# A change to a kernel

A Trainium2 kernel in raw Bass. Each change is traced through the code before it is run; then its result is given, and at the end why.

## The inputs

From the reference program:

~~~python
kernel_name = 'mk_xattn_ffn_d2_seqx_r4_b799e8'
~~~

The reference program's inputs, by name, type and shape:

~~~text
x: float32 [8, 256, 256]
ctx_1024: float32 [8, 256, 256]
mask_BxSxS2_bk1: bool [8, 256, 256]
L0_xattn_Wq: float32 [256, 256]
L0_xattn_bq: float32 [256]
L0_xattn_Wk: float32 [256, 256]
L0_xattn_bk: float32 [256]
L0_xattn_Wv: float32 [256, 256]
L0_xattn_bv: float32 [256]
L0_xattn_Wo: float32 [256, 256]
L0_xattn_bo: float32 [256]
L0_ffn_w_gate: float32 [704, 256]
L0_ffn_w_up: float32 [704, 256]
L0_ffn_w_down: float32 [256, 704]
L1_xattn_W_Q: float32 [256, 1024]
L1_xattn_W_K: float32 [256, 1024]
L1_xattn_W_V: float32 [256, 1024]
L1_xattn_W_O: float32 [1024, 256]
L1_ffn_w1: float32 [256, 1024]
L1_ffn_b1: float32 [1024]
L1_ffn_w2: float32 [1024, 256]
L1_ffn_b2: float32 [256]
~~~

## The kernel

This version passes the check below. Parts that the changes do not touch are left out, as marked.

~~~python
from contextlib import ExitStack
import concourse.bass as bass
from concourse import mybir
F32 = mybir.dt.float32
U8 = mybir.dt.uint8
I32 = mybir.dt.int32
ALU = mybir.AluOpType
ACT = mybir.ActivationFunctionType
AX_X = mybir.AxisListType.X
P = 128
BATCH, SEQ, DM = 8, 256, 256
GROUP = 512
TILES = GROUP // P
GROUPS = BATCH * SEQ // GROUP
KC = DM // P
HEADS = 16
DK0, DK1 = 16, 64
PAD0 = 32
QUADS = HEADS * PAD0 // P
PAIRS = HEADS * DK1 // P
UNITS = HEADS * (GROUP // SEQ)
FF0, FF1 = 704, 1024
FC0 = -(-FF0 // P)
FC1 = FF1 // P
BLOCK = 16
LN_EPS = 1e-5
CLIP = 1e-12
MASKED = -1.0e30
FIX = 1.5 * 2.0 ** 15
STEP = 0.25
KNOT = 1.5 * 2.0 ** 21
DOWN = STEP / 2 - 2.0 ** -9
EXPONENT = 0x7F800000
GRID = 1.5 * 2.0 ** 22
TIES_DOWN = 1.0 + 2.0 ** -21
PRING, TRING = 5, 3
LEAD = 3
GELUS = 5
AHEAD, BEHIND = 2, 2
FINISH_AT = range(8, 8 + 4 * TILES, 4)
VALUES_AT = (1, TILES)
HALF_FF = FF0 // 2
PIECE = 384
PIECES_FIRST, PIECE_EVERY = 5, 3
class Jobs:
    def __init__(self):
        self.turns = [0] * 8
        self.place = {}
    def add(self, key, bank):
        self.place[key] = (bank, self.turns[bank])
        self.turns[bank] += 1
class Pass:
    def __init__(self, jobs, ahead, again, turn):
        self.jobs, self.ahead, self.again, self.turn = jobs, ahead, again, turn
    def count(self, key, done):
        bank, n = self.jobs.place[key]
        return self.turn * self.again[bank] + (self.ahead[bank] + n + done)
def jobs_layer0(with_last_layer):
    jobs = Jobs()
    for m in range(QUADS):
        jobs.add(("k0", m), 4 + m)
    for t in range(TILES):
        jobs.add(("v0", t), t)
    for c in range(KC):
        jobs.add(("xT0", c), 6 + c)
    if with_last_layer:
        jobs_last_hidden(jobs)
    for m in range(QUADS):
        jobs.add(("q0", m), m)
    if with_last_layer:
        jobs_last_out(jobs)
    for i in range(UNITS):
        jobs.add(("s0", i), i % 4)
        jobs.add(("t0", i), 4 + i % 2)
    for q in range(QUADS):
        jobs.add(("pv0", q), 6 + q % 2)
    for q in range(QUADS):
        jobs.add(("sum0", q), q)
    for t in range(TILES):
        jobs.add(("o0", t), 4 + t)
    return jobs
def jobs_last_hidden(jobs):
    for c in range(KC):
        jobs.add(("xT3", c), 4 + c)
    for m in range(FC1):
        jobs.add(("f", m), m % 4)
def jobs_last_out(jobs):
    for t in range(TILES):
        jobs.add(("o2", t), 4 + t)
def jobs_weights(weight_jobs):
    jobs = Jobs()
    for n in range(len(weight_jobs)):
        jobs.add(("w", n), n % 8)
    return jobs
def jobs_middle():
    jobs = Jobs()
    for m in range(PAIRS):
        jobs.add(("k1", m), m)
    for c in range(KC):
        jobs.add(("xT1", c), 4 + c)
    for t in range(TILES + 2):
        if t < TILES:
            for n in range(4):
                jobs.add(("gu", t, n), n)
        if t in VALUES_AT:
            for n in range(2):
                jobs.add(("v1", VALUES_AT.index(t), n), (6, 0)[VALUES_AT.index(t)] + n)
        if 1 <= t <= TILES:
            for n in range(2):
                jobs.add(("hT", t - 1, n), 4 + n)
        if t >= 2:
            jobs.add(("d", t - 2), 6 + t % 2)
    for t in range(len(VALUES_AT), TILES):
        for n in range(2):
            jobs.add(("v1", t, n), (2 * t - 2 + n) % 4)
    for c in range(KC):
        jobs.add(("xT2", c), 4 + c)
    for m in range(PAIRS):
        jobs.add(("q1", m), (m + 2) % 8)
    for i in range(UNITS):
        jobs.add(("s1", i), i % 4)
        jobs.add(("t1", i), 4 + i % 2)
    for p in range(PAIRS):
        jobs.add(("pv1", p), 6 + p % 2)
    for t in range(TILES):
        jobs.add(("o1", t), t)
    return jobs
def jobs_last_layer():
    jobs = Jobs()
    jobs_last_hidden(jobs)
    jobs_last_out(jobs)
    return jobs
def unit0(i):
    return i // 8, i // 4 % 2, i % 4
def unit1(i):
    return i // 4, i // 2 % 2, i % 2
def xattn_ffn_twice(nc, x, ctxT, mask, wq0, bq0, wk0, bk0, wv0, bv0, wo0, wgate, wup, wdown,
                    wq1, wk1, wv1, wo1, w1, b1, w2, b2, ident, spread, out):
    up_blocks = [(w, r, c) for w in range(2) for r in range(FC0) for c in range(KC)]
    down_blocks = [(2, r, c) for r in range(KC) for c in range(FC0)]
    weight_blocks = up_blocks + down_blocks
    weight_jobs = [weight_blocks[n:n + 4] for n in range(0, len(weight_blocks), 4)]
    opening, weights, middle, crossing, closing = (
        jobs_layer0(False), jobs_weights(weight_jobs), jobs_middle(), jobs_layer0(True), jobs_last_layer())
    nothing = [0] * 8
    before_loop = [a + b for a, b in zip(opening.turns, weights.turns)]
    before_last = [a + b for a, b in zip(before_loop, middle.turns)]
    in_turn = [a + b for a, b in zip(middle.turns, crossing.turns)]
    def opening_pass():
        return Pass(opening, nothing, nothing, 0)
    def weights_pass():
        return Pass(weights, opening.turns, nothing, 0)
    def middle_pass(g):
        return Pass(middle, before_loop, in_turn, g)
    def crossing_pass(g):
        return Pass(crossing, before_last, in_turn, g)
    def closing_pass():
        return Pass(closing, before_last, in_turn, GROUPS - 1)
    with ExitStack() as ctx:
        def sb(name, shape, dt=F32):
            return ctx.enter_context(nc.sbuf_tensor(name, shape, dt))
        def sem(name):
            return ctx.enter_context(nc.semaphore(name))
        bank = [ctx.enter_context(nc.psum_tensor(f"bank{b}", [P, 512], F32)) for b in range(8)]
        wq0_s, wk0_s = sb("wq0_s", [P, KC, QUADS * P]), sb("wk0_s", [P, KC, QUADS * P])
        wv0_s, wo0_s = sb("wv0_s", [P, KC, DM]), sb("wo0_s", [P, QUADS, DM])
        wgu_s = sb("wgu_s", [P, KC, 2, FF0])
        wd_s = sb("wd_s", [P, FC0, DM])
        wq1_s, wk1_s, wv1_s = (sb(n, [P, KC, HEADS * DK1]) for n in ("wq1_s", "wk1_s", "wv1_s"))
        wo1_s = sb("wo1_s", [P, PAIRS, DM])
        w1_s, w2_s = sb("w1_s", [P, KC, FF1]), sb("w2_s", [P, FC1, DM])
        bq0_s, bk0_s, b1_s = sb("bq0_s", [P, QUADS]), sb("bk0_s", [P, QUADS]), sb("b1_s", [P, FC1])
        bv0_s, b2_s = sb("bv0_s", [P, DM]), sb("b2_s", [P, DM])
        ident_s, spread_s = sb("ident_s", [P, P]), sb("spread_s", [P, P])
        holder = sb("holder", [P, 1 + UNITS])
        minus_half = sb("minus_half", [P, TILES])
        gelu_bias = sb("gelu_bias", [P, 3])
        x_s, ctxT_s = sb("x_s", [P, TILES, DM]), sb("ctxT_s", [P, KC, GROUP])
        mask_s, maskbias = sb("mask_s", [P, 4, SEQ // 4], I32), sb("maskbias", [P, 4, SEQ])
        res_a, res_b = sb("res_a", [P, TILES, DM]), sb("res_b", [P, TILES, DM])
        xn, xnT = sb("xn", [P, TILES, DM]), sb("xnT", [P, KC, GROUP])
        ffn_out = sb("ffn_out", [P, TILES, DM])
        stats, moments = sb("stats", [P, TILES, 6]), sb("moments", [P, TILES, 2])
        var_eps, rstd = sb("var_eps", [P, TILES]), sb("rstd", [P, TILES])
        v0 = sb("v0", [P, TILES, HEADS, PAD0])
        big_q, big_k, big_v, big_c = (sb(n, [P, 8, GROUP]) for n in ("big_q", "big_k", "big_v", "big_c"))
        ring = sb("ring", [P, PRING + TRING, 2 * SEQ])
        row_max, row_sum, row_inv = (sb(n, [P, UNITS, 2]) for n in ("row_max", "row_sum", "row_inv"))
        block_max, scale, inv_scale = (sb(n, [P, TILES * DM // BLOCK]) for n in ("block_max", "scale", "inv_scale"))
        xn0 = res_a
        k0, q0 = big_k[:, 0:QUADS, :], big_k[:, QUADS:2 * QUADS, :]
        c0raw, c0 = big_c[:, 0:QUADS, :], big_c[:, QUADS:2 * QUADS, :]
        q1, k1, c1 = big_q, big_k, big_c
        v1 = big_v[:, :, :].rearrange("p (t n) c -> p t (n c)", t=TILES)
        hT = big_c[:, 0:FC0, :]
        yT = big_q
        gelu_buf = [big[:, 4 * n:4 * n + 4, :] for big, n in ((big_v, 0), (big_v, 1), (big_c, 0), (big_c, 1), (ring, 0))]
        xn0T = ring[:, 4:4 + KC, :]
        probs = [ring[:, n, :].rearrange("p (a k) -> p a k", a=2) for n in range(PRING)]
        probsT = [ring[:, PRING + n, :].rearrange("p (a q) -> p a q", a=2) for n in range(TRING)]
        flat_ring = ring[:, :, :].rearrange("p n c -> p (n c)")
        fp4_temps = flat_ring[:, 0:1024], flat_ring[:, 1024:2048]
        hid = [flat_ring[:, 2048 + n * FC0 * P:2048 + (n + 1) * FC0 * P] for n in range(2)]
        gate_raw = big_q[:, :, :].rearrange("p a b -> p (a b)")[:, 0:FC0 * DM].rearrange("p (r k) -> p r k", k=DM)
        up_raw = big_q[:, :, :].rearrange("p a b -> p (a b)")[:, FC0 * DM:2 * FC0 * DM].rearrange("p (r k) -> p r k", k=DM)
        down_raw = big_v[:, 0:3, :].rearrange("p a b -> p (a b)").rearrange("p (r k) -> p r k", r=KC)
        weight_pieces = [raw.rearrange("p r k -> p (r k)")[:, n:n + PIECE] for raw in (gate_raw, up_raw) for n in range(0, FC0 * DM, PIECE)]
        weight_pieces += [down_raw[:, r, n * HALF_FF:(n + 1) * HALF_FF] for r in range(KC) for n in range(2)]
        def piece(n):
            cols = weight_pieces[n].shape[-1]
            blocks, of = cols // BLOCK, n % 2 * (PIECE // BLOCK)
            return (weight_pieces[n].rearrange("p (b e) -> p b e", e=BLOCK), scale[:, of:of + blocks], inv_scale[:, of:of + blocks],
                    big_v[:, 3 + n % 2, 0:cols], big_v[:, 5 + n % 2, 0:cols])
        keys_loaded, values_loaded, queries_loaded = sem("keys_loaded"), sem("values_loaded"), sem("queries_loaded")
        rest_loaded, fp4_loaded, l1_loaded = sem("rest_loaded"), sem("fp4_loaded"), sem("l1_loaded")
        x_loaded, ctx_loaded, mask_loaded = sem("x_loaded"), sem("ctx_loaded"), sem("mask_loaded")
        stored, out_free = sem("stored"), sem("out_free")
        consts_set, fp4_cleared = sem("consts_set"), sem("fp4_cleared")
        bq0_scaled, wscale, wnormal, wstep, wquant = sem("bq0_scaled"), sem("wscale"), sem("wnormal"), sem("wstep"), sem("wquant")
        filled = [sem(f"filled{b}") for b in range(8)]
        drained = [sem(f"drained{b}") for b in range(8)]
        ln_stats, ln_moments, ln_var, ln_rstd, xn_ready = (sem(n) for n in ("ln_stats", "ln_moments", "ln_var", "ln_rstd", "xn_ready"))
        quant = sem("quant")
        max0, inv0, clipped0 = sem("max0"), sem("inv0"), sem("clipped0")
        bias_ready, exp1, inv1, norm1_dve, norm1_pool = (sem(n) for n in ("bias_ready", "exp1", "inv1", "norm1_dve", "norm1_pool"))
        silu_ready, hid_ready = sem("silu_ready"), sem("hid_ready")
        g_knot, g_line, g_low, g_high, g_relu, g_diff, y_ready = (sem(n) for n in ("g_knot", "g_line", "g_low", "g_high", "g_relu", "g_diff", "y_ready"))
        o_bias, o_round, out_ready = sem("o_bias"), sem("o_round"), sem("out_ready")
        def is_filled(at, key):
            return filled[at.jobs.place[key][0]], at.count(key, 1)
        def is_drained(at, key):
            return drained[at.jobs.place[key][0]], at.count(key, 1)
        def psum(at, key):
            return bank[at.jobs.place[key][0]]
        def fill(at, key):
            return filled[at.jobs.place[key][0]]
        def drain(at, key):
            return drained[at.jobs.place[key][0]]
        x_d = x.rearrange("(g t p) d -> g p t d", p=P, t=TILES)
        out_d = out.rearrange("(g t p) d -> g t p d", p=P, t=TILES)
        ctxT_d = ctxT.rearrange("(c p) (g n) -> g p c n", p=P, n=GROUP)
        mask_d = mask.rearrange("(g b) (a p) k -> g p (b a) k", b=2, p=P)
        block = ctx.enter_context(nc.Block())
        @block.sync
        def _(sp):
            def load_group(g):
                sp.dma_start(x_s[:], x_d[bass.ds(g, 1)].rearrange("a p t d -> p (a t) d")).then_inc(x_loaded, 16)
            def load_ctx(g):
                src = ctxT_d[bass.ds(g, 1)].rearrange("a p c n -> p (a c) n")
                sp.dma_start(ctxT_s[:], src).then_inc(ctx_loaded, 16)
            def load_mask(g):
                src = mask_d[bass.ds(g, 1)].rearrange("a p m k -> p (a m) k")
                sp.dma_start(mask_s[:], src).then_inc(mask_loaded, 16)
            def store_group(g):
                for t in range(TILES):
                    sp.wait_ge(out_ready, g * TILES + t + 1)
                    dst = out_d[bass.ds(g, 1), t].rearrange("a p d -> p (a d)")
                    sp.dma_start(dst, res_b[:, t, :]).then_inc(stored, 16)
                sp.wait_ge(stored, g * (16 * TILES) + 16 * TILES)
                sp.sem_inc(out_free, 1)
# ... lines 261 to 290 left out
            def ln_power(n):
                pool.wait_ge(ln_var, n + 1)
                pool.tensor_tensor(rstd[:], var_eps[:], minus_half[:], ALU.pow).then_inc(ln_rstd, 1)
            def mask_to_bias():
                pool.tensor_scalar(maskbias[:], mask_s[:].bitcast(U8), MASKED, None, ALU.mult).then_inc(bias_ready, 1)
            def normalize_second_heads(g):
                for i in range(UNITS):
                    if unit1(i)[2] == 1:
                        pool.wait_ge(inv1, g * UNITS + i + 1)
                        for a in range(2):
                            ins = pool.tensor_tensor(probs[i % PRING][:, a, :], probs[i % PRING][:, a, :],
                                                     row_inv[:, i, a:a + 1].to_broadcast([P, SEQ]), ALU.mult)
                        ins.then_inc(norm1_pool, 1)
            def gelu_difference(g, m, buf):
                pool.wait_ge(g_high, g * FC1 + m + 1)
                pool.tensor_tensor(buf[:, 2, :], buf[:, 3, :], buf[:, 2, :], ALU.subtract).then_inc(g_diff, 1)
            def gelu_finish(g, m, buf):
                pool.wait_ge(g_relu, g * FC1 + m + 1)
                pool.wait_ge(g_line, g * (3 * FC1) + 3 * m + 3)
                pool.tensor_tensor(yT[:, m, :], buf[:, 1, :], buf[:, 0, :], ALU.add).then_inc(y_ready, 1)
            def gelu(g):
                for m in range(FC1 + 1):
                    if m < FC1:
                        gelu_difference(g, m, gelu_buf[m % GELUS])
                    if m >= 1:
                        gelu_finish(g, m - 1, gelu_buf[(m - 1) % GELUS])
            def normalize_piece(n):
                src, sc, inv, val, pw = piece(n)
                pool.wait_ge(wscale, 4 * n + 4)
                pool.tensor_tensor(val.rearrange("p (b e) -> p b e", e=BLOCK), src, inv.unsqueeze(2).to_broadcast(list(src.shape)),
                                   ALU.mult).then_inc(wnormal, 1)
            def round_piece(n):
                src, sc, inv, val, pw = piece(n)
                pool.wait_ge(wstep, 2 * n + 2)
                pool.tensor_tensor(val, val, pw, ALU.add).then_inc(wquant, 1)
                pool.wait_ge(wquant, 3 * n + 1)
                pool.tensor_tensor(val, val, pw, ALU.subtract).then_inc(wquant, 1)
                pool.wait_ge(wquant, 3 * n + 2)
                pool.tensor_tensor(src, val.rearrange("p (b e) -> p b e", e=BLOCK), sc.unsqueeze(2).to_broadcast(list(src.shape)),
                                   ALU.mult).then_inc(wquant, 1)
# ... lines 331 to 355 left out
            def columns_first(w):
                return w.rearrange("(c p) n -> p c n", p=P)
# ... lines 358 to 381 left out
            def evacuate_xT(at, s, dst):
                for c in range(KC):
                    key = (f"xT{s}", c)
                    act.wait_ge(*is_filled(at, key))
                    act.activation(dst[:, c, :], psum(at, key)[:], ACT.Copy).then_inc(drain(at, key), 1)
            def evacuate_probsT(at, s, u):
                key = (f"t{s}", u)
                act.wait_ge(*is_filled(at, key))
                act.activation(probsT[u % TRING][:, :, :].rearrange("p a q -> p (a q)"), psum(at, key)[:], ACT.Copy).then_inc(drain(at, key), 1)
            def hidden(at, m, buf):
                act.wait_ge(*is_filled(at, ("f", m)))
                act.activation(buf[:, 0, :], psum(at, ("f", m))[:], ACT.Identity, bias=b1_s[:, m:m + 1]).then_inc(drain(at, ("f", m)), 1)
            def gelu_ends(g, m, buf):
                act.wait_ge(g_knot, g * (4 * FC1) + 4 * m + 4)
                act.activation(buf[:, 3, :], buf[:, 2, :], ACT.Gelu, bias=gelu_bias[:, 0:1]).then_inc(g_low, 1)
                act.wait_ge(g_low, g * FC1 + m + 1)
                act.activation(buf[:, 2, :], buf[:, 2, :], ACT.Gelu, bias=gelu_bias[:, 1:2]).then_inc(g_high, 1)
            def gelu_above(g, m, buf):
                act.activation(buf[:, 0, :], buf[:, 0, :], ACT.Relu, bias=gelu_bias[:, 2:3]).then_inc(g_relu, 1)
            def layer0_query(at, m):
                act.wait_ge(*is_filled(at, ("q0", m)))
                act.activation(q0[:, m, :], psum(at, ("q0", m))[:], ACT.Identity, bias=bq0_s[:, m:m + 1],
                               scale=float(DK0) ** -0.5).then_inc(drain(at, ("q0", m)), 1)
# ... lines 405 to 417 left out
            def layer0_inputs(at):
                for m in range(QUADS):
                    act.wait_ge(*is_filled(at, ("k0", m)))
                    act.activation(k0[:, m, :], psum(at, ("k0", m))[:], ACT.Identity, bias=bk0_s[:, m:m + 1]).then_inc(drain(at, ("k0", m)), 1)
                evacuate_xT(at, 0, xn0T)
# ... lines 423 to 437 left out
            def evacuate_values(at, t, n):
                key = ("v1", t, n)
                act.wait_ge(*is_filled(at, key))
                act.activation(v1[:, t, 512 * n:512 * (n + 1)], psum(at, key)[:], ACT.Copy).then_inc(drain(at, key), 1)
# ... lines 442 to 501 left out
        def _(dve):
            def blocks_of(ap, nb):
                return ap.rearrange("p (b e) -> p b e", b=nb)
# ... lines 505 to 543 left out
            def step_piece(n):
                src, sc, inv, val, pw = piece(n)
                dve.wait_ge(wnormal, n + 1)
                dve.tensor_scalar(pw.bitcast(I32), val.bitcast(I32), EXPONENT, None, ALU.bitwise_and).then_inc(wstep, 1)
                dve.wait_ge(wstep, 2 * n + 1)
                dve.tensor_scalar(pw, pw, 1.0, GRID, ALU.max, ALU.mult).then_inc(wstep, 1)
# ... lines 550 to 562 left out
            def add_residual(at, name, before, after):
                for t in range(TILES):
                    dve.wait_ge(*is_filled(at, (name, t)))
                    dve.tensor_tensor(after[:, t, :], psum(at, (name, t))[:, 0:DM], before[:, t, :], ALU.add).then_inc(drain(at, (name, t)), 1)
                for t in range(TILES):
                    dve.wait_ge(*is_drained(at, (name, t)))
# ... lines 569 to 596 left out
            def finish_tile(at, g, t):
                dve.wait_ge(*is_drained(at, ("o2", t)))
                dve.tensor_scalar(ffn_out[:, t, :], ffn_out[:, t, :], FIX, FIX, ALU.add, ALU.subtract).then_inc(o_round, 1)
                dve.wait_ge(o_round, g * TILES + t + 1)
                dve.tensor_tensor(res_b[:, t, :], ffn_out[:, t, :], res_b[:, t, :], ALU.add).then_inc(out_ready, 1)
            def layer0_values(at):
                for t in range(TILES):
                    dve.wait_ge(*is_filled(at, ("v0", t)))
                    dve.tensor_tensor(v0[:, t, :, 0:DK0], psum(at, ("v0", t))[:, 0:DM].rearrange("p (h d) -> p h d", d=DK0),
                                      bv0_s[:].rearrange("p (h d) -> p h d", d=DK0), ALU.add).then_inc(drain(at, ("v0", t)), 1)
            def layer0_heads(at, units, finished_group):
                g = finished_group
                for i in range(UNITS + 1):
# ... lines 610 to 622 left out
                    if g is None:
                        n = PIECES_FIRST + i // PIECE_EVERY
                        if i % PIECE_EVERY == 1 and n < len(weight_pieces):
                            scale_piece(n)
                        if i % PIECE_EVERY == 1 + PIECE_EVERY // 2 and n <= len(weight_pieces):
                            step_piece(n - 1)
                    elif i in FINISH_AT:
# ... lines 630 to 702 left out
            step_piece(0)
            for n in range(2, PIECES_FIRST):
                scale_piece(n)
                step_piece(n - 1)
# ... lines 707 to 723 left out
            def wait_free(at, key):
                value = at.count(key, 0)
                if not (isinstance(value, int) and value == 0):
                    pe.wait_ge(drained[at.jobs.place[key][0]], value)
            def product(at, key, dst, pairs):
                wait_free(at, key)
                for n, (lhsT, rhs) in enumerate(pairs):
                    ins = pe.matmul(dst, lhsT, rhs, start=(n == 0), stop=(n == len(pairs) - 1))
                ins.then_inc(fill(at, key), 1)
            def transpose_xn(at, s, src):
                for c in range(KC):
                    key = (f"xT{s}", c)
                    wait_free(at, key)
                    for t in range(TILES):
                        ins = pe.transpose(psum(at, key)[:, t * P:(t + 1) * P], src[:, t, c * P:(c + 1) * P], ident_s[:])
                    ins.then_inc(fill(at, key), 1)
            def transpose_probs(at, key, u):
                wait_free(at, key)
                for a in range(2):
                    for c in range(2):
                        ins = pe.transpose(psum(at, key)[:, c * SEQ + a * P:c * SEQ + (a + 1) * P],
                                           probs[u % PRING][:, a, c * P:(c + 1) * P], ident_s[:])
                ins.then_inc(fill(at, key), 1)
            def transpose_weights(at):
                pe.wait_ge(wquant, 3 * len(weight_pieces))
                for n, blocks in enumerate(weight_jobs):
                    key = ("w", n)
                    wait_free(at, key)
                    for j, (w, r, c) in enumerate(blocks):
                        raw = (gate_raw, up_raw, down_raw)[w]
                        ins = pe.transpose(psum(at, key)[:, j * P:(j + 1) * P], raw[:, r, c * P:(c + 1) * P], ident_s[:])
                    ins.then_inc(fill(at, key), 1)
            def last_hidden(at):
                transpose_xn(at, 3, xn)
                for c in range(KC):
                    pe.wait_ge(*is_drained(at, ("xT3", c)))
                for m in range(FC1):
                    product(at, ("f", m), psum(at, ("f", m))[:], [(w1_s[:, c, m * P:(m + 1) * P], xnT[:, c, :]) for c in range(KC)])
            def last_out(at, g):
                for t in range(TILES):
                    wait_free(at, ("o2", t))
                for m in range(FC1):
                    pe.wait_ge(y_ready, g * FC1 + m + 1)
                    for t in range(TILES):
                        key = ("o2", t)
                        ins = pe.matmul(psum(at, key)[:, 0:DM], yT[:, m, t * P:(t + 1) * P], w2_s[:, m, :], start=(m == 0), stop=(m == FC1 - 1))
                        if m == FC1 - 1:
                            ins.then_inc(fill(at, key), 1)
            def layer0_context(at):
                for m in range(QUADS):
                    product(at, ("k0", m), psum(at, ("k0", m))[:], [(wk0_s[:, c, m * P:(m + 1) * P], ctxT_s[:, c, :]) for c in range(KC)])
                for t in range(TILES):
                    product(at, ("v0", t), psum(at, ("v0", t))[:, 0:DM],
                            [(ctxT_s[:, c, t * P:(t + 1) * P], wv0_s[:, c, :]) for c in range(KC)])
            def layer0_queries(at):
                for c in range(KC):
                    pe.wait_ge(*is_drained(at, ("xT0", c)))
                for m in range(QUADS):
                    product(at, ("q0", m), psum(at, ("q0", m))[:], [(wq0_s[:, c, m * P:(m + 1) * P], xn0T[:, c, :]) for c in range(KC)])
# ... lines 783 to 819 left out
            def values(at, t):
                for n in range(2):
                    product(at, ("v1", t, n), psum(at, ("v1", t, n))[:],
                            [(ctxT_s[:, c, t * P:(t + 1) * P], wv1_s[:, c, 512 * n:512 * (n + 1)]) for c in range(KC)])
# ... lines 824 to 926 left out
def kernel(**inputs):
# ... lines 928 to 931 left out
    def head_columns(w):
        padded = np.zeros((w.shape[0], HEADS, PAD0), w.dtype)
        padded[:, :, 0:DK0] = w.reshape(w.shape[0], HEADS, DK0)
        return padded.reshape(w.shape[0], HEADS * PAD0)
    def as_columns(b):
        return b.reshape(-1, P).T
# ... lines 938 to 967 left out
    for name, a in arrays.items():
        arrays[name] = np.ascontiguousarray(a)
        args[name] = nc.dram_tensor(name, a.shape, mybir.dt.from_np(a.dtype), kind="ExternalInput").ap()
    args["out"] = nc.dram_tensor("out", (BATCH * SEQ, DM), F32, kind="ExternalOutput").ap()
# ... lines 972 to 975 left out
~~~

## The check

Each version is built for the chip and then run in the instruction-level simulator with its race detector on. The run must end, and the outputs must be finite and agree with the reference within bounds. A version can fail by a data race, a semaphore race, a deadlock, NaN or inf, wrong values, a read of memory that it has not written, or a refusal by the build. The simulator fills memory that was never written with NaN and refuses most reads of bytes that still belong to an earlier tile.

## Change 1, to the kernel above

~~~diff
--- before.py
+++ after.py
@@ -41,7 +41,7 @@
 VALUES_AT = (1, TILES)
 HALF_FF = FF0 // 2
 PIECE = 384
-PIECES_FIRST, PIECE_EVERY = 5, 3
+PIECES_FIRST, PIECE_EVERY = 4, 2
 class Jobs:
     def __init__(self):
         self.turns = [0] * 8
~~~

### Trace

1. The diff has one hunk. `PIECES_FIRST, PIECE_EVERY` goes from 5, 3 to 4, 2. `PIECES_FIRST` bounds the printed loop `for n in range(2, PIECES_FIRST):` and offsets `n` in `layer0_heads`. `PIECE_EVERY` sets the period of the two branches there. Through `scale_piece` and `step_piece` it touches `scale`, `inv_scale`, `big_v` rows 3 to 6, and the semaphores wscale, wnormal, wstep and wquant. No shape, bank or allocation changes.

2. How many pieces are there? `FC0 * DM` is 6 * 256 = 1536, and `PIECE` is 384, so `gate_raw` and `up_raw` give 4 pieces each. `down_raw` gives KC * 2 = 4 pieces of 352 columns. `len(weight_pieces)` is 12, so pieces 0 to 11 each need one scale, one step, one normalize and one round.

3. The passing schedule is counted as a baseline. `step_piece(0)` is printed, then n = 2, 3, 4 gives scale 2, step 1, scale 3, step 2, scale 4, step 3. In the loop, `range(UNITS + 1)` is i = 0 to 32, since UNITS = 16 * 2 = 32. `i % 3 == 1` gives scale 5 at i=1, 6 at i=4, and so on to 11 at i=19; i=22 gives n=12, excluded by `n < len(weight_pieces)`. `i % 3 == 1 + 3 // 2`, which is 2, gives step 4 at i=2, up to step 11 at i=23. Steps 0 to 11 run exactly once, so the final wstep is 24. The printed calls thus already account for every step, with none needed from a left-out line. Scales 0 and 1 are not in the printed lines.

4. The same code with the new constants, before the heads: `step_piece(0)`, then n = 2, 3 gives scale 2, step 1, scale 3, step 2. Scales reach piece 3 and steps reach piece 2. The wstep increments so far are 2 * 3 = 6.

5. The scale branch in the loop, `i % PIECE_EVERY == 1`, now means odd i. i=1 gives n=4, i=3 gives n=5, i=15 gives n=11, and i=17 gives n=12, which is excluded. Scales 4 to 11 are each called once, so no piece loses its scale call.

6. The step branch: can `i % PIECE_EVERY == 1 + PIECE_EVERY // 2` be met? With 2 the right side is 1 + 1 = 2, while `i % 2` is 0 or 1. At i=0 it is 0, at i=1 it is 1, at i=16 it is 0, at i=32 it is 0. The branch is false on all 33 trips, so `step_piece(3)` to `step_piece(11)` are never emitted by the printed code.

7. What waits on those steps? `round_piece(n)` has `pool.wait_ge(wstep, 2 * n + 2)`. For n=2 the threshold is 6, which is met. For n=3 it is 8. The printed writers of wstep are the two `then_inc(wstep, 1)` in `step_piece`, which stop at 6. GpSimd therefore waits for ever at piece 3, after at most 9 increments of wquant.

8. Downstream, `transpose_weights` has `pe.wait_ge(wquant, 3 * len(weight_pieces))`, that is 36. With wquant held at 9 the tensor queue stops there, and the weights are never transposed. No printed line raises wquant other than `round_piece`.

9. Could a race be met first? Piece 5 shares `scale` and `inv_scale` columns 24 to 47 with piece 3, because `of` follows `n % 2`. In the passing order scale 5 came after step 3, whose `dve.wait_ge(wnormal, n + 1)` showed normalize 3 finished. That wait is gone now. The body of `scale_piece` is left out, so whether it has its own wait is not visible. `sc` is read late, in the last product of `round_piece`, with nothing in `step_piece` covering that read, so a wait on wquant inside `scale_piece` is what reuse of `sc` needs. Such a wait for piece 3 (12) would itself never be met, stopping VectorE at i=3. This remains a possibility only, and it does not remove the stall.

10. Does the build object? The emitted instructions are the same kinds with the same operands, only fewer. Nothing printed asserts a step count, and semaphores are explicit, so the shortfall shows at run time.

11. Weighing: the missing steps hold on every schedule, and the wait of 8 against a wstep of 6 cannot be met. A race on the shared `inv_scale` columns is possible but rests on unseen lines. The forecast is a hang, with GpSimd at `wstep` 8 and TensorE at `wquant` 36.

Verdict before the run: it deadlocks (chance of passing: 2 in 100).

### Result

The version deadlocked.

~~~text
DeadlockException: Deadlock detected!
simulate(): machine quiescent with 42 timeline(s) still parked — deadlock:
  core 0 I-189: parked on SemWait { wait: SyncWait { sync_type: semaphore, id: 116, ant_name: Some("wstep"), wait_mode: sem_ge_imm, wait_value: Some(8), wait_reg: None }, receive_overhead_ns: 35 }
  core 0 I-2030: parked on SemWait { wait: SyncWait { sync_type: semaphore, id: 117, ant_name: Some("wquant"), wait_mode: sem_ge_imm, wait_value: Some(12), wait_reg: None }, receive_overhead_ns: 7 }
[cut]
~~~

## Trying a fix

Step 6 of the trace found this fault: the step branch's remainder never occurs at period 2. I-189 is the `wstep` wait for 8; I-2030, at `wquant` 12, is likely step 9's. A repair must emit steps 3 to 11 after scales 4 to 12's places.

~~~diff
--- before.py
+++ after.py
@@ -625,5 +625,5 @@
                         if i % PIECE_EVERY == 1 and n < len(weight_pieces):
                             scale_piece(n)
-                        if i % PIECE_EVERY == 1 + PIECE_EVERY // 2 and n <= len(weight_pieces):
+                        if i % PIECE_EVERY == PIECE_EVERY - 1 and n <= len(weight_pieces):
                             step_piece(n - 1)
                     elif i in FINISH_AT:
~~~

At period 2 both branches now fire on odd i: i=1 gives scale 4 then step 3, i=15 gives scale 11 then step 10, and i=17 gives step 11 alone. Each step is emitted once, wstep ends at 24 and wquant can reach 36. The order among pieces equals the passing one. The remaining risk is the denser interleaving with unseen head work, which may hold waits on other queues; that seems small. Chance of passing: 92 in 100.

The patched version passed the check.

The run confirms that the stall is gone and that the race detector accepts the denser schedule; the patched version was not run on a chip. It cures the fault, keeps 4, 2 and gives up nothing. "A repair must emit steps 3 to 11 after scales 4 to 12's places" is false: there is no scale 12, and `step_piece(3)` needs normalize 3, not scale 4. "likely step 9's" guessed at left-out lines.

## Why change 1 failed

The deciding rule is the code's arithmetic together with its wait threshold: a remainder is always smaller than its period, and a wait above the last count is never met. Before the change, 1 + 3 // 2 = 2 was a possible remainder of `i % 3`, so every step was emitted. A chip would be harmed too: the Trainium skill's page on hangs lists unsatisfiable semaphore waits as a cause of one. Not run there.

The trace in hindsight. Steps 6 and 7 decided the case and hold.

Step 8, "the tensor queue stops there", and step 11's TensorE at wquant 36 rested on a guess: the printed part of the message does not show a wait for 36. If VectorE stops at i=3, as step 9 allowed, TensorE likely starves earlier in the heads.

Step 9 relied on the left-out `scale_piece`. A wait of 12 there, ahead of its writes, would rule out its data race on `inv_scale`, since piece 3 would then be fully rounded. No second fault was established, and the patched version passed the same race detector.

To carry over. When a change alters a period used in modulo guards, evaluate each guard's target against the possible remainders and count the calls through the last trip, then compare the resulting increments with every wait threshold on that semaphore.
